# A change to a kernel

A Trainium2 kernel in raw Bass. Each change is traced through the code before it is run; then its result is given, and at the end why.

## The inputs

From the reference program:

~~~python
kernel_name = 'mk_decoder_preln_d1_seqx_r4_d0e231'
~~~

The reference program's inputs, by name, type and shape:

~~~text
x: float32 [32, 256, 256]
ctx_1024: float32 [32, 256, 256]
L0_attn_wq: float32 [256, 256]
L0_attn_bq: float32 [256]
L0_attn_wk: float32 [256, 16]
L0_attn_bk: float32 [16]
L0_attn_wv: float32 [256, 16]
L0_attn_bv: float32 [16]
L0_attn_wo: float32 [256, 256]
L0_attn_bo: float32 [256]
L0_xattn_Wi: float32 [256, 256]
L0_xattn_bi: float32 [256]
L0_xattn_Wg: float32 [256, 256]
L0_xattn_bg: float32 [256]
L0_xattn_A: float32 [256, 256]
L0_xattn_Bm: float32 [256, 256]
L0_xattn_Wo: float32 [256, 256]
L0_xattn_bo: float32 [256]
L0_xattn_decay: float32 [1, 16, 1]
L0_ffn_weight_int8: int8 [256, 256]
L0_ffn_weight_scale: float32 [256, 1]
L0_ffn_bias: float32 [256]
~~~

## The kernel

This version passes the check below. Parts that the changes do not touch are left out, as marked.

~~~python
from contextlib import ExitStack
import concourse.bass as bass
from concourse import mybir
ALU = mybir.AluOpType
ACT = mybir.ActivationFunctionType
F32 = mybir.dt.float32
BF16 = mybir.dt.bfloat16
F16 = mybir.dt.float16
I8 = mybir.dt.int8
AX_X = mybir.AxisListType.X
AX_XY = mybir.AxisListType.XY
RMAX = bass.bass_isa.ReduceOp.max
P = 128
B = 32
S = 256
D = 256
H = 16
HD = D // H
KD = D // P
NTOK = B * S
LN_EPS = 1e-5
# ... lines 22 to 38 stand in the diff
    def c(self, stage):
        return self.j - stage
    def active(self, stage):
        return not isinstance(self.g, int) or 0 <= RING * self.g + self.c(stage) < B
    def batch(self, stage):
        return self.g * RING + self.c(stage)
    def ring(self, stage, n=RING):
        return self.c(stage) % n
    def count(self, stage, per, m):
        return self.g * (RING * per) + (per * self.c(stage) + m)
    def ring_count(self, stage, per, n=RING):
        return self.g * (RING // n * per) + per * (self.c(stage) // n + 1)
    def before(self):
        return Slot(self.g, self.j - 1)
def wait(eng, sem, value):
    if isinstance(value, int) and value <= 0:
        return
    eng.wait_ge(sem, value)
# ... lines 57 to 81 left out
def bass_decoder_layer(nc, x, ctx_in, wq, bq, wk, bk, wv, bv, wo, bo, Wi, bi, Wg, bg, A, Bm, Wo, bo2, decay,
                       w8, wscale, bias, row_masks, out):
    with ExitStack() as st:
# ... lines 85 to 92 left out
        drive_dram = nc.dram_tensor("drive_rows", (S, B, D), F32).ap()
        ident = sb("ident", [P, P])
        identb = sb("identb", [P, P], BF16)
        wq_sb = sb("wq_sb", [P, KD, D])
        wkv_sb = sb("wkv_sb", [P, KD, P])
        wo_sb = sb("wo_sb", [P, KD, D])
        WiT = sb("WiT", [P, KD, D])
        WgT = sb("WgT", [P, KD, D])
        AT = sb("AT", [P, KD, D])
        BmT = sb("BmT", [P, KD, D])
# ... lines 103 to 105 left out
        bq_c = sb("bq_c", [P, KD])
        kv_bias = sb("kv_bias", [P, 1])
        masks = sb("masks", [P, 4])
        bi_c = sb("bi_c", [P, KD])
        bg_c = sb("bg_c", [P, KD])
# ... lines 111 to 116 left out
        gate = sb("gate", [P, KD, S, B])
        pool = sb("pool", [P, NTOK * D // P])
        qx = pool[:, 0:8192].bitcast(BF16).rearrange("p (r h q) -> p r h q", r=RING, h=H)
        prob = pool[:, 8192:12288].rearrange("p (r k h q) -> p r k h q", r=2, k=KD, h=4)
        x3 = pool[:, :].rearrange("p (n d) -> p n d", d=D)
        xin = sb("xin", [P, 2, KD, D])
        xhat = sb("xhat", [P, KD, D])
        ln1 = sb("ln1", [P, KD, 8])
        xhatT = sb("xhatT", [P, KD, S])
        qf = sb("qf", [P, KD, S])
        qres = sb("qres", [P, KD, S])
        qpart = sb("qpart", [P, 3, KD, S], BF16)
        kf = sb("kf", [P, 3, S])
# ... lines 130 to 132 left out
        vst = sb("vst", [P, RING, KD, 32])
        mx = sb("mx", [P, 2, 32])
        mneg = sb("mneg", [32, P], BF16)
        pvs = sb("pvs", [P, S])
        rsum = sb("rsum", [P, KD, 4])
        attn = sb("attn", [P, KD, D])
        attnT = sb("attnT", [P, KD, S])
        xres = sb("xres", [P, 2, KD, D])
        cin = sb("cin", [P, 2, KD, D])
        csq = sb("csq", [P, KD, S])
        rT = sb("rT", [P, KD, S])
        ln2 = sb("ln2", [P, KD, 8])
        xn2 = sb("xn2", [P, KD, D])
        inp = sb("inp", [P, KD, S])
        th = sb("th", [P, KD, S])
        mix = sb("mix", [P, KD, S])
        drive = sb("drive", [P, KD, D])
# ... lines 150 to 156 left out
        srow = sb("srow", [P, D])
        dblk, xblk = cin[:, :, 0, :], xin[:, :, 0, :]
        state = xres[:, :, :, 0:P]
        scaled = cin
        yout = [xin[:, 0], xin[:, 1], xres[:, 0], xres[:, 1]]
# ... lines 162 to 168 stand in the diff
            q_biased q_high q_res q_mid q_low q_stored k_steps v_ready
            max_scores max_taken max_row scores_ready probs_ready pv_ready pv_copied sums_inv heads_ready
            attnT_ready bias_added x2_ready x2_stored ln2_stats ln2_moments ln2_eps ln2_rstd xn2_ready
            csq_ready r_ready gated inp_ready th_ready gate_ready mixed drive_ready drive_stored kv_copied w8_cast
            a_scaled a_parts state_zero drive_turned u_high u_full u_low step_summed state_ready rows_ready
# ... lines 174 to 179 left out
        V = lambda n: sems[n]
        x_loaded = [sem(f"x_loaded{i}") for i in range(2)]
        res_loaded = [sem(f"res_loaded{i}") for i in range(2)]
        q_loaded = [sem(f"q_loaded{i}") for i in range(RING)]
        dblk_loaded = [sem(f"dblk_loaded{i}") for i in range(2)]
        xblk_loaded = [sem(f"xblk_loaded{i}") for i in range(2)]
        out_stored = [sem(f"out_stored{i}") for i in range(4)]
        max_loaded = [sem(f"max_loaded{i}") for i in range(RING)]
        EMPTIED = {"xhat": "xhatT_ready", "heads": "heads_ready", "ctx": "csq_ready", "attn": "attnT_ready",
                   "v": "v_ready", "xn2": "gated", "max": "max_row",
                   "q": "q_biased", "wo": "x2_ready", "gate": "th_ready",
                   "kv": "kv_copied", "inp": "inp_ready", "drive": "drive_ready"}
        EMPTIED_PER = {"q": 2, "gate": 2, "inp": 2}
        def bank_reader(order, s, i):
            for back in range(1, len(order) + 1):
                name, stage, uses, which = order[i - back]
                t = s if i >= back else s.before()
                if t.active(stage):
                    per = EMPTIED_PER.get(name, 1)
                    return V(EMPTIED[name]), t.count(stage, uses * per, (which + 1) * per)
            return V("setup_e"), len(turned)
        def bank_free(pe, order, s, i):
            at, value = bank_reader(order, s, i)
            wait(pe, at, value)
# ... lines 204 to 207 left out
        def wait_alone(eng, *waits):
            waits = [(at, value if isinstance(value, int) else eng.compute_val(value)) for at, value in waits]
            eng.wait_ge(V("const_set"), 4)
            for at, value in waits:
                wait(eng, at, value)
        @block.gpsimd
        def _(pl):
            pl.memset(ident[:, :], 0.0).then_inc(V("ident_set"), 1)
            pl.memset(power[:, :], -0.5).then_inc(V("const_set"), 1)
            pl.memset(wkv_sb[:, :, :], 0.0).then_inc(V("wkv_zero"), 1)
# ... lines 218 to 236 left out
                    pl.tensor_tensor(qres[:, :, :], qf[:, :, :], qpart[:, 0], ALU.subtract).then_inc(V("q_res"), 1)
# ... lines 238 to 251 left out
            def norm(n, c):
                i = c % 2
                wait_alone(pl, (V("ln3_moments"), n * 2 + (c + 1)))
                pl.tensor_scalar(ln3[:, i, 7:8], ln3[:, i, 7:8], LN_EPS, None, ALU.add).then_inc(V("ln3_eps"), 1)
                pl.wait_ge(V("ln3_eps"), n * 2 + (c + 1))
                pl.tensor_tensor(ln3[:, i, 7:8], ln3[:, i, 7:8], power[:, 0:1], ALU.pow).then_inc(V("ln3_rstd"), 1)
                pl.wait_ge(V("xn3_ready"), n * 2 + (c + 1))
                row = x3[:, bass.ds(n * 2 + c, 1), :].rearrange("p a d -> p (a d)")
                pl.tensor_tensor(row, row, bias_row[:, :], ALU.add).then_inc(V("x3_biased"), 1)
# ... lines 261 to 281 left out
        def _(sp):
# ... lines 283 to 298 left out
            def time_rows(t, s, stage):
                return t[:, bass.ds(s.batch(stage), 1), :].rearrange("(k p) a d -> p (k a) d", p=P)
            def body(s):
                if s.active(LN):
                    i = s.ring(LN, 2)
                    wait(sp, V("xhat_ready"), s.count(LN, 1, -1))
                    sp.dma_start(xin[:, i], rows(x, s, LN)).then_inc(x_loaded[i], 16)
                if s.active(SCORES):
                    i = s.ring(SCORES, 2)
                    wait_alone(sp, (V("x2_stored"), s.count(SCORES, 16, -16)), (V("xn2_ready"), s.count(SCORES, 1, -1)),
                               (V("t_ctx"), s.count(SCORES, 1, -1)))
                    sp.dma_start(xres[:, i], rows(x, s, SCORES)).then_inc(res_loaded[i], 16)
                    sp.dma_start(cin[:, i], rows(ctx_in, s, SCORES)).then_inc(res_loaded[i], 16)
                if s.active(QKV):
                    r = s.ring(QKV)
                    wait_alone(sp, (V("q_low"), s.count(QKV, 1, 1)), (q_loaded[r], s.ring_count(QKV, 96) - 96))
                    sp.dma_start(q_dram[r].rearrange("a (m p) q -> p (a m) q", p=P),
                                 qpart[:, :, :, :].rearrange("p a m q -> p (a m) q")).then_inc(V("q_stored"), 16)
                    wait_alone(sp, (V("q_stored"), s.count(QKV, 16, 16)),
                               (V("scores_ready"), s.count(QKV, STEPS, -3 * STEPS)))
                    for i, part in enumerate(Q_PART):
                        sp.dma_start(qx[ROW0 + HD * i:ROW0 + HD * (i + 1), r],
                                     q_dram[r, part].rearrange("(h d) q -> d h q", d=HD)).then_inc(q_loaded[r], 16)
                if s.active(TAIL):
                    sp.wait_ge(V("x2_ready"), s.count(TAIL, 1, 1))
                    sp.dma_start(time_rows(x2_dram, s, TAIL), xres[:, s.ring(TAIL, 2)]).then_inc(V("x2_stored"), 16)
                if s.active(MAXROW):
                    r = s.ring(MAXROW)
                    sp.wait_ge(V("max_row"), s.count(MAXROW, 1, 1))
# ... lines 328 to 336 stand in the diff
            def block_rows(t, n, c):
                return t[bass.ds(n * 8 + 4 * c, 4), :, :].rearrange("t b d -> (t b) d")
            def load_drive(n, c):
                wait(sp, V("drive_turned"), n * 8 + 4 * (c - 1))
                sp.dma_start(dblk[:, c % 2], block_rows(drive_dram, n, c)).then_inc(dblk_loaded[c % 2], 16)
            def load_residual(n, c):
                wait(sp, V("x3_ready"), n * 2 + (c - 1))
                sp.dma_start(xblk[:, c % 2], block_rows(x2_dram, n, c)).then_inc(xblk_loaded[c % 2], 16)
# ... lines 345 to 354 left out
            def store(n, i):
                sp.wait_ge(V("out_ready"), n * 4 + (i + 1))
# ... lines 357 to 360 left out
            for i in range(4):
                sp.wait_ge(out_stored[i], 16 * 2 * (S // 32))
        @block.tensor
        def _(pe):
# ... lines 365 to 376 left out
            def turn4(src, signal):
                for k in range(KD):
                    for m in range(KD):
                        ins = pe.transpose(tbank[:, k * S + m * P:k * S + (m + 1) * P], src[:, m, k * P:(k + 1) * P],
                                           ident[:, :])
                ins.then_inc(signal, 1)
            def dense(dst, w, act, signal):
                for m in range(KD):
                    for k in range(KD):
                        ins = pe.matmul(dst[:, m * S:(m + 1) * S], w[:, k, m * P:(m + 1) * P], act[:, k, :],
                                        start=(k == 0), stop=(k == KD - 1))
                ins.then_inc(signal, 1)
            def weigh(s, stage, k4):
                r = s.ring(stage)
                pe.wait_ge(V("probs_ready"), s.count(stage, STEPS, 4 * k4 + 4))
                pe.wait_ge(V("v_ready"), s.count(stage, 1, 1))
# ... lines 393 to 406 stand in the diff
                    if s.active(SCORES):
                        r, k4, kt, pair = s.ring(SCORES), step // 4, step % 4 // 2, step % 2
                        if step == 0:
                            pe.wait_ge(max_loaded[r], s.ring_count(SCORES, 32))
                            pe.wait_ge(V("k_steps"), s.count(SCORES, 6, 6))
                        wait(pe, V("probs_ready"), s.count(SCORES, STEPS, step - 1))
# ... lines 413 to 415 left out
                    if s.active(MAXES):
                        r = s.ring(MAXES)
                        if step == 0:
                            pe.wait_ge(q_loaded[r], s.ring_count(MAXES, 96))
                            pe.wait_ge(V("k_steps"), s.count(MAXES, 6, 5))
                        wait(pe, V("max_taken"), s.count(MAXES, STEPS, step - 1))
                        m, h = step // 8, 2 * (step % 8)
                        for e in range(2):
# ... lines 424 to 508 stand in the diff
                                                w[:, k, :], start=(act is inp and m == 0 and k == 0),
                                                stop=(act is mix and k == KD - 1), skip_group_check=True)
                        if act is mix:
                            ins.then_inc(V("d_drive"), 1)
            slots(pe, body)
            pe.wait_ge(V("a_parts"), 3)
            pe.wait_ge(V("drive_ready"), B)
# ... lines 516 to 572 left out
        def _(act):
            def copy(dst, src, signal, func=ACT.Copy, **kw):
                act.activation(dst, src, func, **kw).then_inc(V(signal), 1)
# ... lines 576 to 589 left out
            copy(bg_c[:, :], bg_c[:, :], "bg_halved", scale=0.5)
            for n, (_, dst, scale) in enumerate(turned):
                act.wait_ge(V("setup_t"), n + 1)
                copy(dst[:, :, :].rearrange("p k n -> p (k n)"), dbank[n % 2][:, :], "setup_e", scale=scale)
            act.wait_ge(V("bg_halved"), 1)
            act.wait_ge(V("const_set"), 4)
# ... lines 596 to 602 stand in the diff
                        k4, kt, pair = step // 4, step % 4 // 2, step % 2
                        act.wait_ge(V("scores_ready"), s.count(SCORES, STEPS, step + 1))
                        if step % 4 == 0:
                            wait(act, V("pv_ready"), s.count(SCORES, 4, k4 - 1))
                        copy(prob[:, k4 % 2, kt, 2 * pair:2 * pair + 2, :],
                             sbank[step % 2][:, :].rearrange("p (h q) -> p h q", h=2), "probs_ready", ACT.Exp,
# ... lines 609 to 674 stand in the diff
                for q in range(8):
                    i, q4 = q // 4, q % 4
                    if q4 == 0:
                        wait(act, V("rows_ready"), n * 2 + (i - 1))
                    act.wait_ge(V("step_summed"), n * 8 + (q + 1))
                    copy(state[:, i, :, B * q4:B * (q4 + 1)], mbank[q % 2][:, 0:KD * B].rearrange("p (k b) -> p k b", k=KD),
# ... lines 681 to 686 left out
            def divide(n, i):
                wait(act, V("ff_rounded"), n * 4 + (i - 1))
                act.activation(scaled[:, i % 2].rearrange("p k (t b) -> p k t b", b=B),
                               gate[:, :, bass.ds(n * 32 + 8 * i, 8), :], ACT.Copy,
                               scale=gm[:, 3:4]).then_inc(V("ff_scaled"), 1)
# ... lines 692 to 697 left out
        def _(dve):
            dve.wait_ge(V("setup_e"), len(turned))
            dve.tensor_scalar(qf[:, :, :], AT[:, :, :], -2.0 / GATE_SCALE, None, ALU.mult).then_inc(V("a_scaled"), 1)
            dve.wait_ge(V("a_scaled"), 1)
            dve.tensor_copy(Apart[:, 0], qf[:, :, :]).then_inc(V("a_parts"), 1)
            dve.wait_ge(V("a_parts"), 1)
            dve.tensor_tensor(qres[:, :, :], qf[:, :, :], Apart[:, 0], ALU.subtract).then_inc(V("a_scaled"), 1)
            dve.wait_ge(V("a_scaled"), 2)
            dve.tensor_copy(Apart[:, 1], qres[:, :, :]).then_inc(V("a_parts"), 1)
            dve.wait_ge(V("a_parts"), 2)
            dve.tensor_tensor(Apart[:, 2], qres[:, :, :], Apart[:, 1], ALU.subtract).then_inc(V("a_parts"), 1)
            dve.wait_ge(V("a_parts"), 3)
# ... lines 710 to 720 stand in the diff
                    ins = dve.tensor_tensor(attn[:, m, 64 * k4:64 * (k4 + 1)].rearrange("p (j n) -> p j n", j=4),
                                            t[:, m, :, 0:HD],
                                            rsum[:, m, :].rearrange("p (j a) -> p j a", a=1).broadcast_to((P, 4, HD)), ALU.mult)
                ins.then_inc(V("heads_ready"), 1)
            def stats(src, t, n):
                for m in range(KD):
                    ins = dve.bn_stats(t[:, m, 0:6], src[:, m, :])
                ins.then_inc(V(n + "_stats"), 1)
            def moments(s, stage, t, n):
                wait_alone(dve, (V(n + "_stats"), s.count(stage, 1, 1)))
                for m in range(KD):
                    ins = dve.bn_aggr(t[:, m, 6:8], t[:, m, 0:6])
                ins.then_inc(V(n + "_moments"), 1)
            def norm(s, stage, src, t, dst, n, ready):
                dve.wait_ge(V(n + "_rstd"), s.count(stage, 1, 1))
                for m in range(KD):
                    ins = dve.tensor_scalar(dst[:, m, :], src[:, m, :], t[:, m, 6:7], t[:, m, 7:8], ALU.subtract, ALU.mult)
                ins.then_inc(V(ready), 1)
            def k_step(s, n):
                r = s.ring(QKV)
                if n == 0:
                    dve.wait_ge(V("kv_copied"), s.count(QKV, 1, 1))
                    dve.tensor_scalar(kf[:, 1, :], kf[:, 0, :], masks[:, 0:1], None, ALU.mult).then_inc(V("k_steps"), 1)
                    return
                dve.wait_ge(V("k_steps"), s.count(QKV, 6, n))
                if n == 1 or n == 3:
                    ins = dve.tensor_copy(kh[:, n // 2, :], kf[:, 1 + n // 2, :])
                if n == 2:
                    ins = dve.scalar_tensor_tensor(out=kf[:, 2, :], in0=kh[:, 0, :], scalar=masks[:, 1:2], in1=kf[:, 1, :],
                                                   op0=ALU.mult, op1=ALU.add)
                if n == 4:
                    wait(dve, V("max_scores"), s.count(QKV, STEPS, -3 * STEPS))
                    ins = dve.scalar_tensor_tensor(out=ka[:, r, :], in0=kh[:, 1, :], scalar=masks[:, 2:3], in1=kf[:, 2, :],
                                                   op0=ALU.mult, op1=ALU.add)
                if n == 5:
                    wait(dve, V("scores_ready"), s.count(QKV, STEPS, -3 * STEPS))
                    ins = dve.tensor_scalar(kb[:, r, :], ka[:, r, :], masks[:, 3:4], None, ALU.add)
                ins.then_inc(V("k_steps"), 1)
            def body(s):
                tail, x2 = s.active(TAIL), xres[:, s.ring(TAIL, 2)]
                for step in range(STEPS):
                    k4 = {5: 0, 9: 1, 13: 2}.get(step)
# ... lines 763 to 766 left out
                    if s.active(MAXES):
                        m, h = step // 8, 2 * (step % 8)
                        if step == 0:
                            wait(dve, V("t_max"), s.count(MAXES, 1, -1))
                        dve.wait_ge(V("max_scores"), s.count(MAXES, STEPS, step + 1))
                        dve.tensor_reduce(mx[:, s.ring(MAXES, 2), H * m + h:H * m + h + 2],
                                          mbank[step % 2][:, :].rearrange("p (e q) -> p e q", e=2), AX_X, ALU.max)\
                           .then_inc(V("max_taken"), 1)
                    if step == 1 and tail:
# ... lines 776 to 798 stand in the diff
                            for k in range(KD):
# ... lines 800 to 840 stand in the diff
            dve.wait_ge(V("gate_ready"), B)
            dve.wait_ge(V("x2_stored"), 16 * B)
            dve.wait_ge(V("pv_ready"), 4 * B)
            dve.memset(state[:, 1, :, 3 * B:4 * B], 0.0).then_inc(V("state_zero"), 1)
            dve.wait_ge(V("state_zero"), 1)
            def row_work(n, c, piece):
# ... lines 847 to 850 left out
                if piece == 0:
                    dve.wait_ge(V("rows_ready"), done)
                    dve.wait_ge(V("xblk_biased"), done)
                    dve.tensor_tensor(row, sbank[i][:, 0:D], xblk[:, i], ALU.add).then_inc(V("x3_ready"), 1)
# ... lines 855 to 859 left out
                if piece == 2:
                    dve.wait_ge(V("ln3_rstd"), done)
                    dve.tensor_scalar(xn3, row.rearrange("p (k t b) -> p k t b", k=KD, b=B), ln3[:, i, 6:7], ln3[:, i, 7:8],
                                      ALU.subtract, ALU.mult).then_inc(V("xn3_ready"), 1)
# ... lines 864 to 942 left out
~~~

## The check

Each version is built for the chip and then run in the instruction-level simulator with its race detector on. The run must end, and the outputs must be finite and agree with the reference within bounds. A version can fail by a data race, a semaphore race, a deadlock, NaN or inf, wrong values, a read of memory that it has not written, or a refusal by the build. The simulator fills memory that was never written with NaN and refuses most reads of bytes that still belong to an earlier tile.

## Change 1, to the kernel above

~~~diff
--- before.py
+++ after.py
@@ -22,17 +22,17 @@
 QUANT_EPS = 1e-5
 ROUND = 1.5 * 2.0 ** 23
 GATE_SCALE = 1024.0
-LN, QKV, MAXES, MAXROW, SCORES, TAIL = range(6)
+LN, QKV, MAXES, MAXROW, SCORES, TAIL, GATE = range(7)
 RING = 4
 STEPS = 16
 ROW0 = 32
 Q_PART = [0, 0, 0, 1, 1, 2]
 K_PART = [0, 1, 2, 0, 1, 0]
-T_ORDER = [("heads", TAIL, 4, 3), ("xhat", QKV, 1, 0), ("attn", TAIL, 1, 0), ("heads", SCORES, 4, 0),
-           ("ctx", TAIL, 1, 0), ("v", QKV, 1, 0), ("max", MAXROW, 1, 0), ("heads", SCORES, 4, 1),
-           ("xn2", TAIL, 1, 0), ("heads", SCORES, 4, 2)]
-D0_ORDER = [("q", QKV, 1, 0), ("kv", QKV, 1, 0), ("gate", TAIL, 1, 0)]
-D1_ORDER = [("wo", TAIL, 1, 0), ("inp", TAIL, 1, 0), ("drive", TAIL, 1, 0)]
+T_ORDER = [("xhat", QKV, 1, 0), ("xn2", GATE, 1, 0), ("attn", TAIL, 1, 0), ("ctx", TAIL, 1, 0)]
+H_ORDER = [("heads", TAIL, 4, 3), ("heads", SCORES, 4, 0), ("max", MAXROW, 1, 0), ("heads", SCORES, 4, 1),
+           ("v", QKV, 1, 0), ("heads", SCORES, 4, 2)]
+D0_ORDER = [("q", QKV, 1, 0), ("wo", TAIL, 1, 0), ("gate", GATE, 1, 0)]
+D1_ORDER = [("inp", GATE, 1, 0), ("kv", QKV, 1, 0), ("drive", GATE, 1, 0)]
 class Slot:
     def __init__(self, g, j):
         self.g, self.j = g, j
@@ -162,7 +162,8 @@
         quant = csq[:, :, :].bitcast(BF16).rearrange("p i (k b q) -> p i k b q", k=KD, b=2)
         quantT = th[:, :, :].bitcast(BF16).rearrange("p i (k b q) -> p i k b q", k=KD, b=2)
         bank = [psum(f"bank{i}", [P, 512]) for i in range(8)]
-        mbank, sbank, pvbank, tbank = bank[0:2], bank[2:4], bank[4], bank[5]
+        mbank, sbank, pvbank, tbank = bank[0:2], bank[2:4], bank[4][:, 0:S], bank[5]
+        hbank = bank[4][:, S:2 * S]
         dbank = bank[6:8]
         names = """w_ready ident_set wkv_zero const_set setup_t setup_e
             x_raw ln1_stats ln1_moments ln1_eps ln1_rstd xhat_ready xhatT_ready
@@ -328,9 +329,9 @@
                     for k in range(KD):
                         sp.dma_start(qx[0:1, r, :, k * P:(k + 1) * P], mneg[H * k:H * (k + 1), :])\
                           .then_inc(max_loaded[r], 16)
-                if s.active(TAIL):
-                    sp.wait_ge(V("drive_ready"), s.count(TAIL, 1, 1))
-                    sp.dma_start(time_rows(drive_dram, s, TAIL), drive[:, :, :]).then_inc(V("drive_stored"), 16)
+                if s.active(GATE):
+                    sp.wait_ge(V("drive_ready"), s.count(GATE, 1, 1))
+                    sp.dma_start(time_rows(drive_dram, s, GATE), drive[:, :, :]).then_inc(V("drive_stored"), 16)
             slots(sp, body)
             sp.wait_ge(V("drive_stored"), 16 * B)
             sp.wait_ge(V("x2_stored"), 16 * B)
@@ -393,14 +394,14 @@
                 wait(pe, V("pv_copied"), s.count(stage, 4, k4))
                 for kt in range(KD):
                     for j in range(4):
-                        ins = pe.matmul(pvbank[32 * j:32 * (j + 1), 0:S], vst[:, r, kt, :], prob[:, k4 % 2, kt, j, :],
+                        ins = pe.matmul(pvbank[32 * j:32 * (j + 1), :], vst[:, r, kt, :], prob[:, k4 % 2, kt, j, :],
                                         start=(kt == 0), stop=(kt == KD - 1), skip_group_check=True)
                 ins.then_inc(V("pv_ready"), 1)
             def turn_heads(s, stage, k4, i):
                 pe.wait_ge(V("pv_copied"), s.count(stage, 4, k4 + 1))
-                bank_free(pe, T_ORDER, s, i)
+                bank_free(pe, H_ORDER, s, i)
                 for m in range(KD):
-                    ins = pe.transpose(tbank[:, m * P:(m + 1) * P], pvs[:, m * P:(m + 1) * P], ident[:, :])
+                    ins = pe.transpose(hbank[:, m * P:(m + 1) * P], pvs[:, m * P:(m + 1) * P], ident[:, :])
                 ins.then_inc(V("t_heads"), 1)
             def body(s):
                 for step in range(STEPS):
@@ -424,85 +425,86 @@
                             ins = pe.matmul(mbank[step % 2][:, e * S:(e + 1) * S], qx[:, r, h + e, m * P:(m + 1) * P],
                                             ka[:, r, :], start=True, stop=True)
                         ins.then_inc(V("max_scores"), 1)
-                    if step == 0 and s.active(TAIL):
-                        weigh(s, TAIL, 3)
-                    if step == 1 and s.active(TAIL):
-                        turn_heads(s, TAIL, 3, 0)
+                    if step == 0:
+                        if s.active(TAIL):
+                            weigh(s, TAIL, 3)
+                        if s.active(QKV):
+                            pe.wait_ge(V("xhat_ready"), s.count(QKV, 1, 1))
+                            bank_free(pe, T_ORDER, s, 0)
+                            turn4(xhat, V("t_xhat"))
+                    if step == 1:
+                        if s.active(TAIL):
+                            turn_heads(s, TAIL, 3, 0)
+                        if s.active(GATE):
+                            pe.wait_ge(V("xn2_ready"), s.count(GATE, 1, 1))
+                            bank_free(pe, T_ORDER, s, 1)
+                            turn4(xn2, V("t_xn2"))
                     if step == 2 and s.active(QKV):
-                        pe.wait_ge(V("xhat_ready"), s.count(QKV, 1, 1))
-                        bank_free(pe, T_ORDER, s, 1)
-                        turn4(xhat, V("t_xhat"))
-                    if step == 3:
-                        if s.active(TAIL):
-                            pe.wait_ge(V("heads_ready"), s.count(TAIL, 4, 4))
-                            bank_free(pe, T_ORDER, s, 2)
-                            turn4(attn, V("t_attn"))
-                        if s.active(QKV):
-                            pe.wait_ge(V("xhatT_ready"), s.count(QKV, 1, 1))
-                            bank_free(pe, D0_ORDER, s, 0)
-                            dense(dbank[0], wq_sb, xhatT, V("d_q"))
+                        pe.wait_ge(V("xhatT_ready"), s.count(QKV, 1, 1))
+                        bank_free(pe, D0_ORDER, s, 0)
+                        dense(dbank[0], wq_sb, xhatT, V("d_q"))
+                    if step == 3 and s.active(TAIL):
+                        pe.wait_ge(V("heads_ready"), s.count(TAIL, 4, 4))
+                        bank_free(pe, T_ORDER, s, 2)
+                        turn4(attn, V("t_attn"))
                     if step == 4 and s.active(SCORES):
                         weigh(s, SCORES, 0)
                     if step == 5:
                         if s.active(SCORES):
-                            turn_heads(s, SCORES, 0, 3)
-                        if s.active(TAIL):
-                            pe.wait_ge(V("attnT_ready"), s.count(TAIL, 1, 1))
+                            turn_heads(s, SCORES, 0, 1)
+                        if s.active(GATE):
+                            pe.wait_ge(V("gated"), s.count(GATE, 1, 1))
                             bank_free(pe, D1_ORDER, s, 0)
-                            for m in range(KD):
-                                for k in range(KD):
-                                    ins = pe.matmul(dbank[1][:, m * D:(m + 1) * D], attnT[:, k, m * P:(m + 1) * P],
-                                                    wo_sb[:, k, :], start=(k == 0), stop=(k == KD - 1))
-                            ins.then_inc(V("d_wo"), 1)
-                    if step == 6:
-                        if s.active(TAIL):
-                            pe.wait_ge(res_loaded[s.ring(TAIL, 2)], s.ring_count(TAIL, 32, 2))
-                            bank_free(pe, T_ORDER, s, 4)
-                            turn4(cin[:, s.ring(TAIL, 2)], V("t_ctx"))
-                        if s.active(QKV):
-                            bank_free(pe, D0_ORDER, s, 1)
+                            dense(dbank[1], WiT, rT, V("d_inp"))
+                    if step == 6 and s.active(TAIL):
+                        pe.wait_ge(V("attnT_ready"), s.count(TAIL, 1, 1))
+                        bank_free(pe, D0_ORDER, s, 1)
+                        for m in range(KD):
                             for k in range(KD):
-                                ins = pe.matmul(dbank[0][:, 0:S], wkv_sb[:, k, :], xhatT[:, k, :], start=(k == 0),
-                                                stop=(k == KD - 1))
-                            ins.then_inc(V("d_kv"), 1)
+                                ins = pe.matmul(dbank[0][:, m * D:(m + 1) * D], attnT[:, k, m * P:(m + 1) * P],
+                                                wo_sb[:, k, :], start=(k == 0), stop=(k == KD - 1))
+                        ins.then_inc(V("d_wo"), 1)
                     if step == 7 and s.active(QKV):
-                        wait_alone(pe, (V("kv_copied"), s.count(QKV, 1, 1)), bank_reader(T_ORDER, s, 5))
-                        for m in range(KD):
-                            ins = pe.transpose(tbank[:, m * HD:(m + 1) * HD], kf[0:HD, 0, m * P:(m + 1) * P],
-                                               ident[0:HD, 0:HD])
-                        ins.then_inc(V("t_v"), 1)
+                        bank_free(pe, D1_ORDER, s, 1)
+                        for k in range(KD):
+                            ins = pe.matmul(dbank[1][:, 0:S], wkv_sb[:, k, :], xhatT[:, k, :], start=(k == 0),
+                                            stop=(k == KD - 1))
+                        ins.then_inc(V("d_kv"), 1)
                     if step == 8:
                         if s.active(SCORES):
                             weigh(s, SCORES, 1)
                         if s.active(MAXROW):
                             pe.wait_ge(V("max_taken"), s.count(MAXROW, STEPS, STEPS))
-                            bank_free(pe, T_ORDER, s, 6)
-                            pe.transpose(tbank[0:32, 0:P], mx[:, s.ring(MAXROW, 2), :], ident[:, :]).then_inc(V("t_max"), 1)
-                    if step == 9 and s.active(SCORES):
-                        turn_heads(s, SCORES, 1, 7)
-                    if step == 10 and s.active(TAIL):
-                        pe.wait_ge(V("xn2_ready"), s.count(TAIL, 1, 1))
-                        bank_free(pe, T_ORDER, s, 8)
-                        turn4(xn2, V("t_xn2"))
-                    if step == 11 and s.active(TAIL):
-                        pe.wait_ge(V("gated"), s.count(TAIL, 1, 1))
-                        bank_free(pe, D1_ORDER, s, 1)
-                        dense(dbank[1], WiT, rT, V("d_inp"))
+                            bank_free(pe, H_ORDER, s, 2)
+                            pe.transpose(hbank[0:32, 0:P], mx[:, s.ring(MAXROW, 2), :], ident[:, :]).then_inc(V("t_max"), 1)
+                    if step == 9:
+                        if s.active(SCORES):
+                            turn_heads(s, SCORES, 1, 3)
+                        if s.active(GATE):
+                            pe.wait_ge(V("inp_ready"), s.count(GATE, 2, 2))
+                            bank_free(pe, D0_ORDER, s, 2)
+                            dense(dbank[0], WgT, inp, V("d_gate"))
+                    if step == 10:
+                        if s.active(QKV):
+                            wait_alone(pe, (V("kv_copied"), s.count(QKV, 1, 1)), bank_reader(H_ORDER, s, 4))
+                            for m in range(KD):
+                                ins = pe.transpose(hbank[:, m * HD:(m + 1) * HD], kf[0:HD, 0, m * P:(m + 1) * P],
+                                                   ident[0:HD, 0:HD])
+                            ins.then_inc(V("t_v"), 1)
+                        if s.active(TAIL):
+                            pe.wait_ge(res_loaded[s.ring(TAIL, 2)], s.ring_count(TAIL, 32, 2))
+                            bank_free(pe, T_ORDER, s, 3)
+                            turn4(cin[:, s.ring(TAIL, 2)], V("t_ctx"))
                     if step == 12 and s.active(SCORES):
                         weigh(s, SCORES, 2)
-                    if step == 13:
-                        if s.active(SCORES):
-                            turn_heads(s, SCORES, 2, 9)
-                        if s.active(TAIL):
-                            pe.wait_ge(V("inp_ready"), s.count(TAIL, 2, 2))
-                            bank_free(pe, D0_ORDER, s, 2)
-                            dense(dbank[0], WgT, inp, V("d_gate"))
-                    if step >= 14 and s.active(TAIL):
-                        w, act = ((BmT, inp), (AT, mix))[step - 14]
+                    if step == 13 and s.active(SCORES):
+                        turn_heads(s, SCORES, 2, 5)
+                    if step in (11, 14) and s.active(GATE):
+                        w, act = (BmT, inp) if step == 11 else (AT, mix)
                         if act is inp:
                             bank_free(pe, D1_ORDER, s, 2)
                         else:
-                            pe.wait_ge(V("mixed"), s.count(TAIL, 1, 1))
+                            pe.wait_ge(V("mixed"), s.count(GATE, 1, 1))
                         for m in range(KD):
                             for k in range(KD):
                                 ins = pe.matmul(dbank[1][:, m * D:(m + 1) * D], act[:, k, m * P:(m + 1) * P],
@@ -596,7 +598,7 @@
             def pv_copy(s, stage, k4):
                 act.wait_ge(V("pv_ready"), s.count(stage, 4, k4 + 1))
                 wait(act, V("t_heads"), s.count(stage, 4, k4))
-                copy(pvs[:, :], pvbank[:, 0:S], "pv_copied")
+                copy(pvs[:, :], pvbank, "pv_copied")
             def body(s):
                 for step in range(STEPS):
                     if s.active(SCORES):
@@ -609,66 +611,66 @@
                              scale=1.0 / D ** 0.5)
                     if step == 0 and s.active(TAIL):
                         pv_copy(s, TAIL, 3)
-                    if step == 2 and s.active(QKV):
+                    if step == 1 and s.active(QKV):
                         act.wait_ge(V("t_xhat"), s.count(QKV, 1, 1))
                         wait(act, V("d_kv"), s.count(QKV, 1, 0))
                         copy(xhatT[:, :, :].rearrange("p k q -> p (k q)"), tbank[:, :], "xhatT_ready")
-                    if step == 3:
+                    if step == 3 and s.active(QKV):
+                        act.wait_ge(V("d_q"), s.count(QKV, 1, 1))
+                        wait(act, V("q_res"), s.count(QKV, 1, 0))
+                        for m in range(KD):
+                            copy(qf[:, m, :], dbank[0][:, m * S:(m + 1) * S], "q_biased", ACT.Identity, bias=bq_c[:, m:m + 1])
+                    if step == 4:
+                        if s.active(SCORES):
+                            pv_copy(s, SCORES, 0)
                         if s.active(TAIL):
                             act.wait_ge(V("t_attn"), s.count(TAIL, 1, 1))
                             wait(act, V("d_wo"), s.count(TAIL, 1, 0))
                             copy(attnT[:, :, :].rearrange("p k q -> p (k q)"), tbank[:, :], "attnT_ready")
+                    if step == 5 and s.active(QKV):
+                        act.wait_ge(V("q_biased"), s.count(QKV, 2, 2))
+                        wait(act, V("q_stored"), s.count(QKV, 16, 0))
+                        copy(qpart[:, 0], qf[:, :, :], "q_high")
+                    if step == 6 and s.active(GATE):
+                        act.wait_ge(V("d_inp"), s.count(GATE, 1, 1))
+                        wait(act, V("d_drive"), s.count(GATE, 1, 0))
+                        for m in range(KD):
+                            copy(inp[:, m, :], dbank[1][:, m * S:(m + 1) * S], "inp_ready", ACT.Identity,
+                                 bias=bi_c[:, m:m + 1])
+                    if step == 8:
+                        if s.active(SCORES):
+                            pv_copy(s, SCORES, 1)
                         if s.active(QKV):
-                            act.wait_ge(V("d_q"), s.count(QKV, 1, 1))
-                            wait(act, V("q_res"), s.count(QKV, 1, 0))
-                            for m in range(KD):
-                                copy(qf[:, m, :], dbank[0][:, m * S:(m + 1) * S], "q_biased", ACT.Identity, bias=bq_c[:, m:m + 1])
-                    if step == 4:
-                        if s.active(SCORES):
-                            pv_copy(s, SCORES, 0)
+                            act.wait_ge(V("d_kv"), s.count(QKV, 1, 1))
+                            wait(act, V("t_v"), s.count(QKV, 1, 0))
+                            wait(act, V("k_steps"), s.count(QKV, 6, 0))
+                            copy(kf[:, 0, :], dbank[1][:, 0:S], "kv_copied", ACT.Identity, bias=kv_bias[:, 0:1])
+                        if s.active(MAXROW):
+                            act.wait_ge(V("t_max"), s.count(MAXROW, 1, 1))
+                            if s.before().active(MAXROW):
+                                wait(act, max_loaded[s.before().ring(MAXROW)], s.before().ring_count(MAXROW, 32))
+                            copy(mneg[:, :], hbank[0:32, 0:P], "max_row", scale=-1.0)
+                    if step == 10 and s.active(GATE):
+                        act.wait_ge(V("d_gate"), s.count(GATE, 1, 1))
+                        wait(act, V("gate_ready"), s.count(GATE, 1, 0))
+                        for m in range(KD):
+                            copy(th[:, m, :], dbank[0][:, m * S:(m + 1) * S], "th_ready", ACT.Tanh, bias=bg_c[:, m:m + 1],
+                                 scale=0.5)
+                    if step == 11:
                         if s.active(QKV):
-                            act.wait_ge(V("q_biased"), s.count(QKV, 2, 2))
-                            wait(act, V("q_stored"), s.count(QKV, 16, 0))
-                            copy(qpart[:, 0], qf[:, :, :], "q_high")
-                    if step == 6:
+                            act.wait_ge(V("t_v"), s.count(QKV, 1, 1))
+                            wait(act, V("pv_ready"), s.count(QKV, 4, -12))
+                            copy(vst[:, s.ring(QKV), :, 0:HD], hbank[:, 0:KD * HD].rearrange("p (k n) -> p k n", k=KD),
+                                 "v_ready")
                         if s.active(TAIL):
                             act.wait_ge(V("t_ctx"), s.count(TAIL, 1, 1))
                             wait(act, V("r_ready"), s.count(TAIL, 1, 0))
                             copy(csq[:, :, :].rearrange("p k q -> p (k q)"), tbank[:, :], "csq_ready", ACT.Square)
-                        if s.active(QKV):
-                            act.wait_ge(V("d_kv"), s.count(QKV, 1, 1))
-                            wait(act, V("t_v"), s.count(QKV, 1, 0))
-                            wait(act, V("k_steps"), s.count(QKV, 6, 0))
-                            copy(kf[:, 0, :], dbank[0][:, 0:S], "kv_copied", ACT.Identity, bias=kv_bias[:, 0:1])
-                    if step == 7 and s.active(QKV):
-                        act.wait_ge(V("t_v"), s.count(QKV, 1, 1))
-                        wait(act, V("pv_ready"), s.count(QKV, 4, -12))
-                        copy(vst[:, s.ring(QKV), :, 0:HD], tbank[:, 0:KD * HD].rearrange("p (k n) -> p k n", k=KD), "v_ready")
-                    if step == 8:
-                        if s.active(SCORES):
-                            pv_copy(s, SCORES, 1)
-                        if s.active(MAXROW):
-                            act.wait_ge(V("t_max"), s.count(MAXROW, 1, 1))
-                            if s.before().active(MAXROW):
-                                wait(act, max_loaded[s.before().ring(MAXROW)], s.before().ring_count(MAXROW, 32))
-                            copy(mneg[:, :], tbank[0:32, 0:P], "max_row", scale=-1.0)
-                    if step == 11 and s.active(TAIL):
-                        act.wait_ge(V("d_inp"), s.count(TAIL, 1, 1))
-                        wait(act, V("d_drive"), s.count(TAIL, 1, 0))
-                        for m in range(KD):
-                            copy(inp[:, m, :], dbank[1][:, m * S:(m + 1) * S], "inp_ready", ACT.Identity,
-                                 bias=bi_c[:, m:m + 1])
                     if step == 12 and s.active(SCORES):
                         pv_copy(s, SCORES, 2)
-                    if step == 13 and s.active(TAIL):
-                        act.wait_ge(V("d_gate"), s.count(TAIL, 1, 1))
-                        wait(act, V("gate_ready"), s.count(TAIL, 1, 0))
-                        for m in range(KD):
-                            copy(th[:, m, :], dbank[0][:, m * S:(m + 1) * S], "th_ready", ACT.Tanh, bias=bg_c[:, m:m + 1],
-                                 scale=0.5)
-                    if step == 15 and s.active(TAIL):
-                        act.wait_ge(V("d_drive"), s.count(TAIL, 1, 1))
-                        wait(act, V("drive_stored"), s.count(TAIL, 16, 0))
+                    if step == 15 and s.active(GATE):
+                        act.wait_ge(V("d_drive"), s.count(GATE, 1, 1))
+                        wait(act, V("drive_stored"), s.count(GATE, 16, 0))
                         copy(drive[:, :, :].rearrange("p k q -> p (k q)"), dbank[1][:, :], "drive_ready")
             slots(act, body)
             def step8(n):
@@ -710,11 +712,11 @@
             dve.wait_ge(V("w_ready"), 16 * N_LOADS)
             def heads_sums(s, stage, k4):
                 dve.wait_ge(V("t_heads"), s.count(stage, 4, k4 + 1))
-                t = tbank[:, 0:KD * P].rearrange("p (m j n) -> p m j n", m=KD, j=4)
+                t = hbank[:, 0:KD * P].rearrange("p (m j n) -> p m j n", m=KD, j=4)
                 dve.reciprocal(rsum[:, :, :], t[:, :, :, HD]).then_inc(V("sums_inv"), 1)
             def heads_scaled(s, stage, k4):
                 dve.wait_ge(V("sums_inv"), s.count(stage, 4, k4 + 1))
-                t = tbank[:, 0:KD * P].rearrange("p (m j n) -> p m j n", m=KD, j=4)
+                t = hbank[:, 0:KD * P].rearrange("p (m j n) -> p m j n", m=KD, j=4)
                 if k4 == 0:
                     wait(dve, V("t_attn"), s.count(stage, 1, 0))
                 for m in range(KD):
@@ -776,23 +778,42 @@
                         heads_scaled(s, TAIL, 3)
                     if k4 is not None and s.active(SCORES):
                         heads_scaled(s, SCORES, k4)
-                    if step == 5 and tail:
+                    if step == 2 and s.active(GATE):
+                        dve.wait_ge(V("t_xn2"), s.count(GATE, 1, 1))
+                        dve.wait_ge(V("r_ready"), s.count(GATE, 1, 1))
+                        dve.tensor_tensor(rT[:, :, :].rearrange("p k q -> p (k q)"), tbank[:, :],
+                                          rT[:, :, :].rearrange("p k q -> p (k q)"), ALU.mult).then_inc(V("gated"), 1)
+                    if step == 6 and s.active(QKV):
+                        dve.wait_ge(V("q_res"), s.count(QKV, 1, 1))
+                        dve.tensor_copy(qpart[:, 1], qres[:, :, :]).then_inc(V("q_mid"), 1)
+                    if step == 7 and tail:
                         dve.wait_ge(V("d_wo"), s.count(TAIL, 1, 1))
                         dve.wait_ge(V("bias_added"), s.count(TAIL, 1, 1))
-                        dve.tensor_tensor(x2.rearrange("p k d -> p (k d)"), dbank[1][:, :],
+                        dve.tensor_tensor(x2.rearrange("p k d -> p (k d)"), dbank[0][:, :],
                                           x2.rearrange("p k d -> p (k d)"), ALU.add).then_inc(V("x2_ready"), 1)
-                    if step == 6:
-                        if tail:
-                            dve.wait_ge(V("x2_ready"), s.count(TAIL, 1, 1))
-                            stats(x2, ln2, "ln2")
-                        if s.active(QKV):
-                            dve.wait_ge(V("q_res"), s.count(QKV, 1, 1))
-                            dve.tensor_copy(qpart[:, 1], qres[:, :, :]).then_inc(V("q_mid"), 1)
+                    if step == 8 and tail:
+                        dve.wait_ge(V("x2_ready"), s.count(TAIL, 1, 1))
+                        stats(x2, ln2, "ln2")
+                    if step == 9:
                         if tail:
                             moments(s, TAIL, ln2, "ln2")
-                    if step == 7:
-                        if s.active(QKV):
-                            k_step(s, 0)
+                        if s.active(LN):
+                            i = s.ring(LN, 2)
+                            dve.wait_ge(x_loaded[i], s.ring_count(LN, 16, 2))
+                            stats(xin[:, i], ln1, "ln1")
+                    if step == 10 and s.active(LN):
+                        moments(s, LN, ln1, "ln1")
+                    if step in (9, 10, 11, 12, 13, 14) and s.active(QKV):
+                        k_step(s, step - 9)
+                    if step == 11 and tail:
+                        wait(dve, V("t_xn2"), s.count(TAIL, 1, 0))
+                        norm(s, TAIL, x2, ln2, xn2, "ln2", "xn2_ready")
+                    if step == 12:
+                        if s.active(GATE):
+                            dve.wait_ge(V("th_ready"), s.count(GATE, 2, 2))
+                            wait(dve, V("d_drive"), s.count(GATE, 1, 0))
+                            dve.scalar_tensor_tensor(out=mix[:, :, :], in0=th[:, :, :], scalar=-1.0, in1=inp[:, :, :],
+                                                     op0=ALU.add, op1=ALU.mult).then_inc(V("mixed"), 1)
                         if tail:
                             dve.wait_ge(V("csq_ready"), s.count(TAIL, 1, 1))
                             wait(dve, V("d_inp"), s.count(TAIL, 1, 0))
@@ -800,41 +821,11 @@
                                 ins = dve.tensor_tensor_scan(rT[:, k, :], decay_c[:, k:k + 1].broadcast_to((P, S)),
                                                              csq[:, k, :], 0.0, ALU.mult, ALU.add)
                             ins.then_inc(V("r_ready"), 1)
-                        if s.active(QKV):
-                            k_step(s, 1)
-                    if step == 8:
-                        if s.active(QKV):
-                            k_step(s, 2)
-                        if tail:
-                            wait(dve, V("t_xn2"), s.count(TAIL, 1, 0))
-                            norm(s, TAIL, x2, ln2, xn2, "ln2", "xn2_ready")
-                        if s.active(QKV):
-                            k_step(s, 3)
-                    if step in (9, 10) and s.active(QKV):
-                        k_step(s, step - 5)
-                    if step == 10:
-                        if tail:
-                            dve.wait_ge(V("t_xn2"), s.count(TAIL, 1, 1))
-                            dve.wait_ge(V("r_ready"), s.count(TAIL, 1, 1))
-                            dve.tensor_tensor(rT[:, :, :].rearrange("p k q -> p (k q)"), tbank[:, :],
-                                              rT[:, :, :].rearrange("p k q -> p (k q)"), ALU.mult).then_inc(V("gated"), 1)
-                    if step == 11 and s.active(LN):
-                        i = s.ring(LN, 2)
-                        dve.wait_ge(x_loaded[i], s.ring_count(LN, 16, 2))
-                        stats(xin[:, i], ln1, "ln1")
-                    if step == 12 and s.active(LN):
-                        moments(s, LN, ln1, "ln1")
-                    if step == 14:
-                        if tail:
-                            dve.wait_ge(V("th_ready"), s.count(TAIL, 2, 2))
-                            wait(dve, V("d_drive"), s.count(TAIL, 1, 0))
-                            dve.scalar_tensor_tensor(out=mix[:, :, :], in0=th[:, :, :], scalar=-1.0, in1=inp[:, :, :],
-                                                     op0=ALU.add, op1=ALU.mult).then_inc(V("mixed"), 1)
-                        if s.active(LN):
-                            wait(dve, V("t_xhat"), s.count(LN, 1, 0))
-                            norm(s, LN, xin[:, s.ring(LN, 2)], ln1, xhat, "ln1", "xhat_ready")
-                    if step == 15 and tail:
-                        dve.tensor_scalar(gate[:, :, :, bass.ds(s.batch(TAIL), 1)].rearrange("p k q a -> p k (q a)"),
+                    if step == 14 and s.active(LN):
+                        wait(dve, V("t_xhat"), s.count(LN, 1, 0))
+                        norm(s, LN, xin[:, s.ring(LN, 2)], ln1, xhat, "ln1", "xhat_ready")
+                    if step == 15 and s.active(GATE):
+                        dve.tensor_scalar(gate[:, :, :, bass.ds(s.batch(GATE), 1)].rearrange("p k q a -> p k (q a)"),
                                           th[:, :, :], 0.5 * GATE_SCALE, 0.5 * GATE_SCALE, ALU.mult, ALU.add)\
                            .then_inc(V("gate_ready"), 1)
             slots(dve, body)
~~~

### Trace

1. The hunks in order.
 - Stages and orders: GATE is stage 6. `T_ORDER` drops to four users, `H_ORDER` is new, `D0_ORDER`/`D1_ORDER` swap wo and kv.
 - PSUM: `pvbank` becomes `bank[4][:, 0:S]`, and `hbank = bank[4][:, S:2 * S]`.
 - SP: the drive store moves to GATE.
 - PE helpers: `weigh` writes the sliced `pvbank`; `turn_heads` writes `hbank` under `H_ORDER`.
 - PE body: xhat step 0, xn2 1, q 2, attn 3, inp 5, wo (dbank[0]) 6, kv (dbank[1]) 7, max 8, gate 9, v and ctx 10, drive 11 and 14.
 - ACT: copies move to match; max and v are read from `hbank`.
 - DVE: heads read `hbank`; gated 2, x2 7, ln2 8-9, k steps 9-14, xn2 11, mixed and scan 12, gate 15.

2. GATE counts. Batch c sits in TAIL at slot c+5 and in GATE at slot c+6. Batch 0 has GATE at slot 6, and batch 31 at slot 37. `slots` is left out, so whether it reaches slot 37 is not shown; no finding rests on it.

3. Does `tbank` stay ordered? xhat waits for the previous slot's ctx (`csq_ready`), xn2 for `xhatT_ready`, attn for `gated`, ctx for `attnT_ready`. When a stage is inactive, `bank_reader` steps further back. Each of the four reads is waited for by the next writer, so this closes.

4. Do the dense banks stay ordered? In dbank[0], q waits for the earlier gate (`th_ready`, 2 per batch), wo for `q_biased`, gate for `x2_ready`. In dbank[1], inp waits for `drive_ready`, kv for `inp_ready`, drive for `kv_copied`. The drive group opens at step 11 and closes at 14; no other dbank[1] matmul falls between. Closed.

5. Is there a cycle of waits? Follow one slot: PE 5 inp needs DVE 2 `gated`; ACT 6 makes `inp_ready`; PE 6 wo needs ACT 4; DVE 7 makes `x2_ready`; PE 9 gate needs both; ACT 10 makes `th_ready`; DVE 12 uses it. ctx goes PE 10, ACT 11, DVE 12. kv goes PE 7, ACT 8, then DVE 9 and PE 10. Every arrow runs forward in step order. No deadlock appears in the printed lines.

6. Do SBUF tensors carried over the slot boundary survive? `rT` of batch c is scanned at TAIL step 12 after `wait(dve, V("d_inp"), s.count(TAIL, 1, 0))`, so batch c-1 has been consumed by the dense step. It is gated at the next slot's step 2, before the next scan. `xn2` is overwritten at step 11 only after `t_xn2` of the earlier batch. `mix` and `inp` wait for `d_drive`. `xres` and `cin` loads wait for `x2_stored`, `xn2_ready` and `t_ctx`. All close.

7. Bank 4 now holds two independent users. `[P, 512]` F32 is 2048 bytes, one bank; `pvbank` is columns 0-255 and `hbank` columns 256-511. The Trainium skill's PSUM page says two engines on one bank and quadrant at once collide even on disjoint columns, and that guarding must be by bank × quadrant. So the question is whether every cross-engine pair over bank 4 is ordered, not only pairs within one half.

8. Step 8, a middle slot, SCORES batch n and MAXROW batch n+1. PE issues `weigh(s, SCORES, 1)`, whose last matmul raises `pv_ready` to 4n+2. PE then does `pe.wait_ge(V("max_taken"), s.count(MAXROW, STEPS, STEPS))`; that row of maxima was taken in the previous slot, so it is satisfied. `bank_free(pe, H_ORDER, s, 2)` steps back one to ("heads", SCORES, 4, 0): `heads_ready` 4n+1, DVE step 5. Neither value says anything about `pv_copied`. PE then writes `hbank[0:32, 0:P]`.

9. On ACT at step 8, `pv_copy(s, SCORES, 1)` does `act.wait_ge(V("pv_ready"), ...)` with 4n+2, then `copy(pvs[:, :], pvbank, "pv_copied")`: 128 partitions, 256 columns of bank 4. It becomes ready at the same event after which PE goes on to the max transpose. PE writes bank 4, quadrant 0, while ACT reads bank 4, quadrant 0. Could ACT's copy be ordered before the transpose? Before the transpose PE waits for nothing that shows it finished: PE first asks for `pv_copied` 4n+2 in `turn_heads` at step 9. Could the transpose be ordered before the copy? ACT waits for `t_max` only after `pv_copy`. Nothing orders the two. Before the change this transpose went to `tbank`, bank 5, so the pair did not exist.

10. Step 12 gives a second pair. ACT step 11 runs Exp (`probs_ready` 16n+12), then copies v out of `hbank[:, 0:KD * HD]`. PE step 12's `weigh(s, SCORES, 2)` waits for `probs_ready` 16n+12, for `v_ready` of the SCORES batch (three batches older than the QKV batch whose v is being copied), and for `pv_copied` 4n+2. The current v copy is not covered by these, so PE may write all four quadrants of bank 4 while ACT reads it.

11. DVE's heads reads against `weigh`: at step 8, MAXES waits for `max_taken` through step 6, which DVE issues after `heads_scaled` of step 5. In the final slots, where MAXES is inactive and SCORES active (batches 30 and 31), that wait goes away and a further unordered pair remains.

12. Do the accumulation bits break values? A `weigh` group is issued whole on PE before any transpose, and TensorE matmuls complete in program order, so a transpose's clearing of bits falls outside an open group. Values would be right apart from the collision.

13. Weighing: dependencies by buffer hold together and no hang is seen. Bank 4 is shared by PE writes and ACT reads with no ordering at step 8 in every slot where both SCORES and MAXROW are active, and again at step 12. The first is met when SCORES of batch 0 runs with MAXROW of batch 1. The forecast is a PSUM bank conflict; the remaining doubt is how strictly disjoint columns of a bank are judged.

Verdict before the run: it fails with a data race (chance of passing: 17 in 100).

### Result

The version failed with a data race.

~~~text
PsumBankConflict: PSUM bank conflict (core 0): Activation READ(bank4) and the earlier PE WRITE(bank4) both use PSUM bank 4, partitions 0-31, and nothing orders them: the earlier instruction is PE instruction #181 and engine Activation is only synchronized with PE instructions through #180.
Prior Instruction I-1355 :  PE Matmult wait:S[heads_ready]>=1 out=[dt.float32@bank4_set+256:[[512, 32], [1, 128]]] in=[dt.float32@ident_set:[[128, 128], [1, 128]], dt.float32@mx_set+32:[[64, 128], [1, 32]]] start_tensor_calc=True stop_tensor_calc=True is_transpose=True tile_size=(128, 32) tile_position=(0, 0)  update:S[t_max]++1
Current Instruction I-4921 : ACT Activation wait:S[t_heads]>=1 out=[dt.float32@pvs_set:[[256, 128], [1, 256]]] in=[dt.float32@bank4_set:[[512, 128], [1, 256]], 0, 1, 0] func=ActivationFunctionType.Copy  update:S[pv_copied]++1
~~~

## Trying a fix

Step 9 found it: PE #181 is the max transpose (`t_max`), I-4921 is `pv_copy` with `k4` 1 of batch 0 (`t_heads` >= 1). The transpose needs `pv_copied`. Steps 10 and 11 name the other gap: each `weigh` needs the last `hbank` reader, chosen by `H_ORDER`.

~~~diff
--- before.py
+++ after.py
@@ -388,8 +388,9 @@
                                         start=(k == 0), stop=(k == KD - 1))
                 ins.then_inc(signal, 1)
-            def weigh(s, stage, k4):
+            def weigh(s, stage, k4, i):
                 r = s.ring(stage)
                 pe.wait_ge(V("probs_ready"), s.count(stage, STEPS, 4 * k4 + 4))
                 pe.wait_ge(V("v_ready"), s.count(stage, 1, 1))
+                bank_free(pe, H_ORDER, s, i)
                 wait(pe, V("pv_copied"), s.count(stage, 4, k4))
                 for kt in range(KD):
@@ -428,5 +429,5 @@
                     if step == 0:
                         if s.active(TAIL):
-                            weigh(s, TAIL, 3)
+                            weigh(s, TAIL, 3, 0)
                         if s.active(QKV):
                             pe.wait_ge(V("xhat_ready"), s.count(QKV, 1, 1))
@@ -449,5 +450,5 @@
                         turn4(attn, V("t_attn"))
                     if step == 4 and s.active(SCORES):
-                        weigh(s, SCORES, 0)
+                        weigh(s, SCORES, 0, 1)
                     if step == 5:
                         if s.active(SCORES):
@@ -473,7 +474,9 @@
                     if step == 8:
                         if s.active(SCORES):
-                            weigh(s, SCORES, 1)
+                            weigh(s, SCORES, 1, 2)
                         if s.active(MAXROW):
                             pe.wait_ge(V("max_taken"), s.count(MAXROW, STEPS, STEPS))
+                            if s.active(SCORES):
+                                pe.wait_ge(V("pv_copied"), s.count(SCORES, 4, 2))
                             bank_free(pe, H_ORDER, s, 2)
                             pe.transpose(hbank[0:32, 0:P], mx[:, s.ring(MAXROW, 2), :], ident[:, :]).then_inc(V("t_max"), 1)
@@ -497,5 +500,5 @@
                             turn4(cin[:, s.ring(TAIL, 2)], V("t_ctx"))
                     if step == 12 and s.active(SCORES):
-                        weigh(s, SCORES, 2)
+                        weigh(s, SCORES, 2, 5)
                     if step == 13 and s.active(SCORES):
                         turn_heads(s, SCORES, 2, 5)
~~~

Every PE write into bank 4 now waits for the previous reader: `weigh` for heads or v by `H_ORDER`, the max transpose for `pv_copied` 4n+2, and `turn_heads` and v as before. The new waits point back in step order: ACT's step 8 copy needs only the `weigh` already issued, and the v copy of step 11 needs PE step 10. A deadlock seems unlikely. The left-out `slots`, and a fault hidden behind the first, remain the main risks. Chance of passing: 82 in 100.

The patched version passed the check.

The passing run confirms the cause and the waits together, and shows that the left-out `slots` hid no further fault that this check finds; it was not run on a chip. No hunk was tested alone. In the forecast, "needs only the `weigh` already issued" is false: `pv_copy` also waits for `t_heads`, raised at step 5. The fault is cured; the max transpose no longer overlaps `pv_copy`, nor `weigh` the v copy. The separate `hbank` stays.

## Why change 1 failed

The deciding rule is that two engines must not be on one PSUM bank and quadrant at once, whichever columns they use. It comes from the message and from the Trainium skill's PSUM page. Before the change, the transposes wrote bank 5 and the weighing bank 4, so waits kept per buffer were enough.

On a chip. That page measured the error and wrong data on trn2 even at disjoint columns, so on a chip the pair can raise the error and give wrong data whenever the two accesses overlap in time.

The trace in hindsight. Step 9 decided it, with the exact pair; step 13 named the batches correctly, 0 and 1.

One false sentence, in step 8: "Neither value says anything about `pv_copied`". `heads_ready` 4n+1 follows `t_heads` 4n+1, which `turn_heads` issues only after `pv_copied` 4n+1. What it leaves open is 4n+2, the copy that races. The conclusion stands.

The result settles the doubt of step 13: disjoint columns of one bank are judged a conflict. The pairs of steps 10 and 11 recount correctly (`probs_ready` 16n+12; slots 34 and 35), but the failing run stopped earlier and the patched version orders them, so no run showed either as a fault. Step 2 rightly left `slots` open, since its lines are left out.

To carry over. When two PSUM tensors are packed into one bank, list every pair of accesses by different engines to one bank and quadrant, whichever columns they use, and find the wait that orders each; waits kept per half of the columns need not be enough.
